# A change to a kernel

A Trainium2 kernel in raw Bass. Each change is traced through the code before it is run; then its result is given, and at the end why.

## The inputs

From the reference program:

~~~python
kernel_name = 'mk_xattn_ffn_d1_seqx_r8_4ef74f'
~~~

The reference program's inputs, by name, type and shape:

~~~text
x: float32 [32, 128, 128]
ctx_1024: float32 [32, 128, 128]
mask_BxS2_bf1: bool [32, 128]
L0_xattn_Wq: float32 [128, 128]
L0_xattn_Wkv: float32 [256, 128]
L0_xattn_Wc: float32 [128, 128]
L0_ffn_router_w: float32 [8, 128]
L0_ffn_w1: float32 [8, 512, 128]
L0_ffn_b1: float32 [8, 512]
L0_ffn_w2: float32 [8, 128, 512]
L0_ffn_b2: float32 [8, 128]
~~~

## The kernel

This version passes the check below. Parts that the changes do not touch are left out, as marked.

~~~python
import math
from contextlib import ExitStack
import concourse.bass as bass
from concourse import mybir
F32 = mybir.dt.float32
BF16 = mybir.dt.bfloat16
U8 = mybir.dt.uint8
I32 = mybir.dt.int32
U32 = mybir.dt.uint32
ALU = mybir.AluOpType
ACT = mybir.ActivationFunctionType
AX = mybir.AxisListType
P = 128
BATCH, SEQ, D = 32, 128, 128
HEADS = 16
HD = D // HEADS
PAIRS = HEADS // 2
GB = 4
GROUPS = BATCH // GB
GT = GB * SEQ
EPS = 1e-5
EXPERTS, FF = 8, 512
FC = FF // P
HALF = P // 2
SLOT = 2 * HD
# ... lines 26 to 30 left out
SLOTS = 8
# ... lines 32 to 41 left out
RING = 3
# ... lines 43 to 61 left out
VW = 16
# ... lines 63 to 73 left out
def bf16_parts(value):
    import numpy as np
    rest, parts = np.float32(value), []
    for _ in range(3):
        bits = np.array(rest, np.float32).view(np.uint32)
        top = np.array((int(bits) & 0xFFFF0000), np.uint32).view(np.float32)
        parts.append(float(top))
        rest = np.float32(rest - top)
    return parts
def xattn_ffn(nc, x, ctx_t, mask, mask_t, wq_t, wkv_t, wc_t, router_t, w1_t, b1, w2_t, b2, out):
    stack = ExitStack()
    with stack:
        def sb(name, shape, dt=F32):
            return stack.enter_context(nc.sbuf_tensor(name, shape, dt))
        def ps(name, shape, dt=F32):
            return stack.enter_context(nc.psum_tensor(name, shape, dt))
        def sem(name):
            return stack.enter_context(nc.semaphore(name))
        xw = sb("xw", [P, BATCH, WIDE])
        xs = xw[:, :, 0:D]
        logits = xw[:, :, D:WIDE]
        x_t = sb("x_t", [P, GT])
        mask_rows8 = sb("mask_rows8", [GROUPS, GT], U8)
        mask_rows = sb("mask_rows", [GROUPS, GT], BF16)
        mask_cols8 = sb("mask_cols8", [P, BATCH], U8)
        mask_cols = sb("mask_cols", [P, BATCH])
# ... lines 100 to 102 left out
        wkv_sb = sb("wkv_sb", [P, 2 * D])
        wc_wide = sb("wc_wide", [P, WIDE])
        ident_wide = sb("ident_wide", [P, WIDE])
        wc_sb, ident = wc_wide[:, 0:D], ident_wide[:, 0:P]
        ident_b = sb("ident_b", [P, P], BF16)
# ... lines 108 to 113 stand in the diff
            sb(name, [P, BATCH]) for name in ("rstd", "var_eps", "qscale", "mean_diff", "moment_sum", "diff_sq"))
        moments2 = sb("moments2", [P, BATCH, 2])
        rstd2, var_eps2, offset = (sb(name, [P, BATCH]) for name in ("rstd2", "var_eps2", "offset"))
        minus_half = sb("minus_half", [P, 1])
        euler = sb("euler", [P, 1])
        zero = sb("zero", [P, 1])
        xq = sb("xq", [P, GB, D])
        xq_t = sb("xq_t", [P, GT])
        qpart = [sb(f"qpart{i}", [P, GT], BF16) for i in range(3)]
        kpart = [sb(f"kpart{i}", [P, GT], BF16) for i in range(3)]
        krest, qrest = sb("krest", [P, GT]), sb("qrest", [P, GT])
        SW = PAIRS * GT // 2
        stacks = sb("stacks", [P, 2 * RING * SW])
        kstack = [stacks[:, (2 * i) * SW:(2 * i + 1) * SW].bitcast(BF16).rearrange("p (i t) -> p i t", i=PAIRS)
                  for i in range(RING)]
        qstack = [stacks[:, (2 * i + 1) * SW:(2 * i + 2) * SW].bitcast(BF16).rearrange("p (i t) -> p i t", i=PAIRS)
                  for i in range(RING)]
# ... lines 131 to 136 left out
        key_terms, query_terms = (t[0:GROUPS, :].bitcast(BF16)[:, 0:SLOTS * GT].rearrange("g (s t) -> g s t", s=SLOTS)
                                  for t in probs)
        values = [sb(f"values{i}", [P, GB, HEADS, 2 * VW]) for i in range(2)]
        values_at = [t[:].rearrange("p b (i h) c -> p (b i) (h c)", h=2).rearrange("p x (f w) -> p x f w", w=VW)[:, :, 0:4:3, :]
                     for t in values]
        denom = sb("denom", [P, HEADS])
        attn_t = sb("attn_t", [P, 2, SEQ])
        y = sb("y", [P, HEADS, HD])
# ... lines 145 to 156 left out
        before = sb("before", [P, P], BF16)
# ... lines 158 to 164 left out
        row_i = [sb(f"row_i{i}", [P, TOPK, GB], U32) for i in range(RR)]
# ... lines 166 to 172 left out
        def carve(region):
            at = [0]
            def take(words):
                at[0] += words
                assert at[0] <= region.shape[1], (at[0], region.shape)
                return region[:, at[0] - words:at[0]]
            return take
        take = carve(stacks[:])
        found = [take(BATCH * D).rearrange("p (b d) -> p b d", b=BATCH) for _ in range(TOPK)]
        assert 2 * BATCH * D == 4 * SW
# ... lines 183 to 203 left out
        prep = ps("prep", [P, GT])
        tail = ps("tail", [P, GT])
        heads = ps("heads", [P, GT])
        feed = ps("feed", [P, GT])
        shift_ps = prep[:].bitcast(BF16)[0:2 * 4 * PAIRS, 6 * SEQ:7 * SEQ]
        heads_ps = heads[:, 0:2 * SEQ].rearrange("p (h c) -> p h c", c=VW)
        first_total_ps, total_ps = feed[:, GT - EXPERTS:GT], tail[:, GT - EXPERTS:GT]
        rank_ps = [(tail if r == ROUND - 1 else feed)[:, 0:GB * EXPERTS] for r in range(ROUND)]
        proj_ps = prep[:, PROJ:PROJ + WIDE]
        up_ps = [smax[i][:].rearrange("p i q -> p (i q)") for i in range(2)]
        down_ps = [sexp[i][:].rearrange("p i q -> p (i q)")[:, 0:D] for i in range(2)]
        xg_ps = [prep[:, 0:P], heads[:, 0:P]]
        key_terms_d = nc.dram_tensor("key_terms_d", [GROUPS, 2, SLOTS, GT], BF16, kind="Internal").ap()
        query_terms_d = nc.dram_tensor("query_terms_d", [GROUPS, 2, SLOTS, GT], BF16, kind="Internal").ap()
        mask_d = nc.dram_tensor("mask_d", [GROUPS, GT], BF16, kind="Internal").ap()
# ... lines 219 to 225 stand in the diff
        router_loaded = sem("router_loaded")
        xt_turned = sem("xt_turned")
        xt_copied = sem("xt_copied")
        router_centred = sem("router_centred")
        router_set = sem("router_set")
        router_through = sem("router_through")
# ... lines 232 to 238 stand in the diff
        k_loaded = sem("k_loaded")
        q_loaded = sem("q_loaded")
        shift_loaded = [sem(f"shift_loaded{i}") for i in range(2)]
        ident_zero = sem("ident_zero")
        ident_made = sem("ident_made")
        pow_set = sem("pow_set")
# ... lines 245 to 251 stand in the diff
        wq_centred = sem("wq_centred")
        wq_copied = sem("wq_copied")
        values_zero = sem("values_zero")
        values_set = sem("values_set")
        ln_stats = sem("ln_stats")
# ... lines 257 to 259 left out
        ln_scale = sem("ln_scale")
        ctx_masked = sem("ctx_masked")
# ... lines 262 to 266 left out
        k_done = sem("k_done")
        k_split = sem("k_split")
# ... lines 269 to 319 left out
        y_gated = sem("y_gated")
        y_sent = [sem(f"y_sent{i}") for i in range(TRING)]
        found_loaded = [sem(f"found_loaded{i}") for i in range(GROUPS)]
        found_added = sem("found_added")
# ... lines 324 to 334 stand in the diff
        def routed(eng, r, n):
            eng.wait_ge(route_steps[r % RR], ROUTE_STEPS * (r // RR) + n)
        def batches(r):
            return slice(GB * r, GB * (r + 1))
        def rows_gone(eng, r):
            eng.wait_ge(rows_sent[r % RR], 16 * TOPK * GB * (r // RR + 1))
# ... lines 341 to 355 left out
        def table_values(engine, row, t, high):
            return nc.values_load_multi_w_load_instructions(row[0:1, t:min(t + BULK, FIRST if t < FIRST else TILES)], engines=(engine,),
                                                            min_val=0, max_val=high,
                                                            skip_runtime_bounds_check_because="counts of at most TOKENS rows bound it")[1]
        found_d = result_d.rearrange("(k p b) d -> k p b d", k=TOPK, b=BATCH)
# ... lines 361 to 373 stand in the diff
                if g:
                    sp.wait_ge(terms_loaded, 32 * g)
                for tile, terms in ((kstack[g % RING], key_terms_d), (qstack[g % RING], query_terms_d)):
                    src = terms[g].rearrange("h s t -> (h s) t").rearrange("s (o t) -> s o t", o=1)
                    sp.dma_start(tile[SIDE::SLOTS], src.to_broadcast([2 * SLOTS, PAIRS, GT])).then_inc(terms_loaded, 16)
            def load_part(g, part, side):
                if side == "k":
                    sp.wait_ge(k_split, 4 * g + (1, 3, 4)[part])
                    tile, parts, src, landed = kstack[g % RING], K_PARTS, kpart[part], k_loaded
                else:
                    sp.wait_ge(q_split, 4 * g + (1, 3, 4)[part])
                    tile, parts, src, landed = qstack[g % RING], Q_PARTS, qpart[part], q_loaded
                for slot in range(len(parts)):
                    if parts[slot] == part:
                        sp.dma_start(tile[slot::SLOTS], src[:]).then_inc(landed, 16)
            def load_shift(n):
# ... lines 390 to 422 stand in the diff
                    load_terms(g)
                    load_part(g, 0, "k")
                g = feeding(s, 4)
                if g is not None:
                    load_part(g, 1, "k")
                    load_part(g, 2, "k")
                g = feeding(s, 3)
                if g is not None:
                    load_part(g, 0, "q")
                g = feeding(s, 2)
                if g is not None:
                    load_part(g, 1, "q")
# ... lines 435 to 445 stand in the diff
                if s == 13:
                    sp.dma_start(b2_sb[:], b2.to_broadcast([P, EXPERTS * D])).then_inc(bias_loaded, 16)
                if s == 17:
                    sp.wait_ge(consts_made, PAD_CONSTS)
                    sp.dma_start(dispatch_d[EXPERTS * REGION:, :], pad_row[:]).then_inc(idle_rows_stored, 16)
            def load_tile(t, r, at):
                if t >= TRING:
                    sp.wait_ge(y_sent[r], ring_count(t - TRING, r))
                sp.dma_start(xg[r], dispatch_d[bass.ds(at, P), :]).then_inc(xg_loaded[r], 16)
# ... lines 455 to 458 left out
            def store_pad(at):
                sp.dma_start(dispatch_d[bass.ds(at, P), :], pad_row[:]).then_inc(pads_sent, 16)
# ... lines 461 to 468 left out
            for t in range(TILES):
                if t == PADS_AT:
                    sp.wait_ge(table_steps, PADS_STEP)
                    pads = nc.values_load_multi_w_load_instructions(last_row_i[0:1, 0:EXPERTS], engines=(mybir.EngineType.SP,), min_val=0,
                                                                    max_val=EXPERTS * REGION - P,
                                                                    skip_runtime_bounds_check_because="counts of at most TOKENS rows bound it")[1]
# ... lines 475 to 488 left out
            def store_out(g):
                part = slice(GB * g, GB * (g + 1))
                sp.wait_ge(found_added, 2 * (g + 1))
                sp.dma_start(out[:, part, :], xs[:, part, :]).then_inc(out_stored, 16)
# ... lines 493 to 496 left out
            for g in range(FIRST_GROUPS, GROUPS):
                part = slice(GB * g, GB * (g + 1))
# ... lines 499 to 504 left out
        def _(pool):
            nc.gpsimd.memset(ident[:], 0.0).then_inc(ident_zero, 1)
            nc.gpsimd.memset(ident_b[:], 0.0).then_inc(ident_zero, 1)
            nc.gpsimd.memset(centre[:], -1.0 / D).then_inc(ident_zero, 1)
            pool.wait_ge(ident_zero, 3)
            for m, fill in ((ident, 1.0), (centre, 1.0 - 1.0 / D), (ident_b, 1.0)):
                nc.gpsimd.affine_select(out=m[:], in_=m[:], compare_op=ALU.not_equal, fill=fill, base=0,
                                        pattern=[[-1, P]], channel_multiplier=1).then_inc(ident_made, 1)
# ... lines 513 to 526 stand in the diff
                pool.wait_ge(ln_var, part + 1)
# ... lines 528 to 538 stand in the diff
                scale = qscale[:, part].rearrange("p (b o) -> p b o", o=1).to_broadcast([P, GB, D])
                nc.gpsimd.tensor_tensor(xq[:], xs[:, part, :], scale, ALU.mult).then_inc(xq_ready, 1)
            def split_low(g, rest, parts, split):
                pool.wait_ge(split, 4 * g + 3)
                nc.gpsimd.tensor_tensor(parts[2][:], rest[:], parts[1][:], ALU.subtract).then_inc(split, 1)
            def split_shift(n):
                whole, high = shift4[n % 2], high4[n % 2]
                if n >= 2:
                    pool.wait_ge(shift_turned, n - 1)
                pool.wait_ge(max_taken, UNITS * (n + 1))
# ... lines 549 to 573 stand in the diff
                nc.gpsimd.iota(first_row_i[:], [[REGION, EXPERTS]], base=0, channel_multiplier=0).then_inc(iotas_made, 1)
                nc.gpsimd.iota(tile_lim_i[:], [[P - 1, 2], [P, TOKENS // P]], base=0, channel_multiplier=0).then_inc(iotas_made, 1)
                nc.gpsimd.iota(tile_no_i[:], [[1, FIRST]], base=0, channel_multiplier=0).then_inc(iotas_made, 1)
                nc.gpsimd.memset(ones_b[:], 1.0).then_inc(ranks_set, 1)
                nc.gpsimd.memset(before[:], 1.0).then_inc(before_set, 1)
# ... lines 579 to 582 left out
            def row_scale(r):
                at = batches(r)
                pool.wait_ge(ln2_var, r + 1)
                nc.gpsimd.tensor_tensor(rstd2[:, at], var_eps2[:, at],
                                        minus_half[:].to_broadcast([P, GB]), ALU.pow).then_inc(ln2_rstd, 1)
                pool.wait_ge(ln2_rstd, r + 1)
                pool.wait_ge(ln2_minus, r + 1)
                nc.gpsimd.tensor_tensor(offset[:, at], moments2[:, at, 0], rstd2[:, at], ALU.mult).then_inc(offset_made, 1)
# ... lines 591 to 599 left out
            def scale_gap(r):
                routed(pool, r, GAP_STEP)
                pool.wait_ge(ln2_rstd, r + 1)
                nc.gpsimd.tensor_tensor(scaled_gap[r % RR][:], gap[r % RR][:], rstd2[:, batches(r)], ALU.mult).then_inc(gap_scaled, 1)
            def share_ratio(r):
                pool.wait_ge(gap_scaled, r + 1)
                nc.gpsimd.tensor_tensor(ratio[r % RR][:], euler[:].to_broadcast([P, GB]), scaled_gap[r % RR][:], ALU.pow).then_inc(ratio_done, 1)
# ... lines 607 to 622 left out
            def send_next(r):
                if sent[r] == 0:
                    send_ready(r)
                send_row(r, sent[r])
                sent[r] += 1
# ... lines 628 to 639 stand in the diff
                g = feeding(s, 6)
                if g is not None:
                    scale_rows(g)
                g = feeding(s, 5)
                if g is not None:
                    split_low(g, krest, kpart, k_split)
# ... lines 646 to 684 left out
            def store_tile(t, r, first=False):
# ... lines 686 to 689 left out
                nc.gpsimd.indirect_dma_start(
                    out=result_d, out_offset=bass.IndirectOffsetOnAxis(ap=xg[r][:, D + 1:D + 2].bitcast(U32), axis=0),
                    in_=y_out[r][:], in_offset=None, bounds_check=TOPK * TOKENS - 1,
                    oob_is_err=False).then_inc(y_sent[r], 16)
            for t in range(TILES):
                store_tile(t, t % TRING, t == 0)
                between(t)
# ... lines 697 to 704 stand in the diff
                act.wait_ge(k_done, g + 1)
                if g:
                    act.wait_ge(k_loaded, 16 * PART_DMAS * g)
                nc.scalar.activation(kpart[0][:], bank[:], ACT.Copy).then_inc(k_split, 1)
            def split_k_rest(g):
                act.wait_ge(k_split, 4 * g + 2)
                nc.scalar.activation(kpart[1][:], krest[:], ACT.Copy).then_inc(k_split, 1)
# ... lines 712 to 724 left out
            def copy_v(g):
                act.wait_ge(v_done, g + 1)
                act.wait_ge(values_set, min(g, 1) + 1)
                if g >= 2:
                    act.wait_ge(attn_done, GB * (g - 1))
                nc.scalar.activation(values_at[g % 2][:, :, :, 0:HD],
                                     feed[:].rearrange("p (x h d) -> p x h d", h=2, d=HD), ACT.Copy).then_inc(v_copied, 1)
# ... lines 732 to 743 left out
            def copy_attn(n):
# ... lines 745 to 747 left out
                nc.scalar.activation(attn_t[:].rearrange("p c q -> p (c q)"), tail[:, 0:2 * SEQ], ACT.Copy).then_inc(attn_copied, 1)
# ... lines 749 to 763 left out
            def norm_row(r, b):
# ... lines 765 to 769 left out
                nc.scalar.activation(rows_out[r % RR][:, b, 0, 0:D], xs[:, n, :], ACT.Identity, bias=offset[:, n:n + 1],
# ... lines 771 to 777 left out
                nc.scalar.activation(rows[:, :, 1, 0:D], rows[:, :, 0, 0:D], ACT.Copy).then_inc(rows_copied, 1)
            act.wait_ge(wq_centred, 1)
            nc.scalar.activation(wq_c[:], heads[:, 0:D], ACT.Copy).then_inc(wq_copied, 1)
            split_k(0, feed)
            copy_xqt(0, prep)
# ... lines 783 to 795 stand in the diff
                if g is not None:
                    split_k(g, feed)
                g = feeding(s, 5)
                if g is not None:
                    copy_xqt(g, feed)
# ... lines 801 to 829 left out
                if g is not None:
                    split_q(g, feed)
# ... lines 832 to 856 left out
            def load_found(t):
# ... lines 858 to 861 left out
                part = slice(GB * g, GB * (g + 1))
# ... lines 863 to 876 left out
        def _(pe):
            def project_k(g, bank):
                pe.wait_ge(ctx_masked, g + 1)
                nc.tensor.matmul(bank[:], wkv_sb[:, 0:D], ctx_m[g % 2][:], start=True, stop=True).then_inc(k_done, 1)
# ... lines 881 to 888 left out
            def project_v(g):
                ctx_ready(pe, g)
                for b in range(GB):
                    last = nc.tensor.matmul(feed[:, b * D:(b + 1) * D], ctx_sb[g % RING][:, b * SEQ:(b + 1) * SEQ],
                                            wkv_sb[:, D:2 * D], start=True, stop=True)
                last.then_inc(v_done, 1)
            def max_pair(n, u, i):
                m, hp = u // 2, u % 2
                rows, ks = slice(HALF * hp, HALF * (hp + 1)), slice(n % GB * SEQ, (n % GB + 1) * SEQ)
                g = n // GB % RING
                return nc.tensor.matmul(smax[hp][:, i, :], qstack[g][rows, 4 * m + i, ks], kstack[g][rows, 4 * m + i, ks],
                                        start=True, stop=True)
            def exp_pair(n, u, i):
                m, hp = u // 2, 1 - u % 2
                rows, ks = slice(HALF * hp, HALF * (hp + 1)), slice(n % GB * SEQ, (n % GB + 1) * SEQ)
                g = n // GB % RING
# ... lines 905 to 927 left out
            def attend(n):
# ... lines 929 to 932 left out
                for c in range(2):
                    for hp in range(2):
                        for j in range(4):
                            h = 2 * (4 * c + j) + hp
                            last = nc.tensor.matmul(tail[32 * j:32 * (j + 1), c * SEQ:(c + 1) * SEQ],
                                                    values[n // GB % 2][:, n % GB, h, :],
                                                    probs[n % 2][:, h * SEQ:(h + 1) * SEQ], start=hp == 0, stop=hp == 1)
                last.then_inc(attn_done, 1)
            def turn_x(g, n):
                pe.wait_ge(y_ready, n)
                for b in range(GB):
                    last = nc.tensor.transpose(heads[:, b * SEQ:(b + 1) * SEQ], xs[:, GB * g + b, :], ident)
# ... lines 945 to 963 left out
            def rank(r):
# ... lines 965 to 971 left out
                nc.tensor.matmul(rank_ps[r], ones_b[:],
                                 carry[:, r, :].rearrange("p (o e) -> p o e", o=1).to_broadcast([P, GB, EXPERTS]),
# ... lines 974 to 986 left out
            pe.wait_ge(kv_loaded, 16)
            project_k(0, feed)
# ... lines 989 to 991 left out
            project_k(1, tail)
            turn_xq(1, heads)
            project_q(1, heads)
            for s in range(LAST_SLOT + 1):
# ... lines 996 to 1005 left out
                if g is not None:
                    pe.wait_ge(v_copied, g - 1)
                    project_k(g, feed)
                g = feeding(s, 5)
                if g is not None:
                    pe.wait_ge(k_split, 4 * g + 2)
                    turn_xq(g, feed)
# ... lines 1013 to 1023 left out
                if 0 <= a < BATCH:
                    if a == 0:
                        pe.wait_ge(k_split, 6)
# ... lines 1027 to 1035 left out
                if g is not None:
                    project_q(g, feed)
                if s % GB == 1 and s // GB < GROUPS:
                    g = s // GB
                    pe.wait_ge(q_split, 4 * min(g + 1, GROUPS - 1) + 2)
                    if g == 0:
                        pe.wait_ge(k_split, 2)
# ... lines 1043 to 1103 left out
                if t == FIRST:
                    pe.wait_ge(table_steps, TABLE_STEPS)
                if t and bulk_at(t):
                    experts = table_values(mybir.EngineType.PE, expert_of, t, EXPERTS - 1)
                between(t)
# ... lines 1109 to 1117 stand in the diff
                for n in range(first, end):
                    nc.vector.bn_stats(stats[:, n, :], xs[:, n, :]).then_inc(ln_stats, 1)
            def row_moments(part):
                at = slice(*LN_PARTS[part])
                dve.wait_ge(ln_stats, at.stop)
                nc.vector.tensor_tensor(mean_diff[:, at], stats[:, at, 1], stats[:, at, 4], ALU.subtract).then_inc(ln_moments, 1)
                nc.vector.tensor_tensor(moment_sum[:, at], stats[:, at, 2], stats[:, at, 5], ALU.add).then_inc(ln_moments, 1)
                dve.wait_ge(ln_moments, 4 * part + 2)
                nc.vector.scalar_tensor_tensor(out=diff_sq[:, at], in0=mean_diff[:, at], scalar=0.25, in1=mean_diff[:, at],
                                               op0=ALU.mult, op1=ALU.mult).then_inc(ln_moments, 1)
                nc.vector.tensor_scalar(moment_sum[:, at], moment_sum[:, at], 1.0 / D, EPS,
                                        ALU.mult, ALU.add).then_inc(ln_moments, 1)
                dve.wait_ge(ln_moments, 4 * part + 4)
                nc.vector.tensor_tensor(var_eps[:, at], moment_sum[:, at], diff_sq[:, at], ALU.add).then_inc(ln_var, 1)
            def split_rest(g, bank, rest, parts, split):
                dve.wait_ge(split, 4 * g + 1)
                nc.vector.tensor_tensor(rest[:], bank[:], parts[0][:], ALU.subtract).then_inc(split, 1)
# ... lines 1135 to 1143 left out
            def normalise(n):
                dve.wait_ge(heads_done, n + 1)
                nc.vector.reciprocal(denom[:], heads_ps[:, :, HD]).then_inc(denom_done, 1)
# ... lines 1147 to 1149 left out
                nc.vector.tensor_tensor(y[:], heads_ps[:, :, 0:HD],
                                        denom[:].rearrange("p (h o) -> p h o", o=1).to_broadcast([P, HEADS, HD]),
                                        ALU.mult).then_inc(y_ready, 1)
            def row_stats2(n):
                dve.wait_ge(resid_done, n + 1)
                nc.vector.bn_stats(stats2[:, n, :], xs[:, n, :]).then_inc(ln2_stats, 1)
# ... lines 1156 to 1158 left out
            def row_var2(r):
                at = batches(r)
                dve.wait_ge(ln2_moments, at.stop)
                nc.vector.tensor_scalar(moments2[:, at, 0], moments2[:, at, 0], -1.0, None, ALU.mult).then_inc(ln2_minus, 1)
                nc.vector.tensor_scalar(var_eps2[:, at], moments2[:, at, 1], EPS, None, ALU.add).then_inc(ln2_var, 1)
            def ids():
                return iota8[:].rearrange("p (o e) -> p o e", o=1).to_broadcast([P, GB, EXPERTS])
            def wide(t, r):
                return t[r % RR][:].rearrange("p (b o) -> p b o", o=1).to_broadcast([P, GB, EXPERTS])
# ... lines 1168 to 1178 left out
            def mark_number(r, k):
                i = r % RR
                routed(dve, r, (2, 8)[k])
                nc.vector.scalar_tensor_tensor(out=tmp8[i][:], in0=tmp8[i][:], scalar=-float(EXPERTS), in1=ids(),
                                               op0=ALU.mult, op1=ALU.add).then_inc(route_steps[i], 1)
# ... lines 1184 to 1187 left out
            def choose(r, k):
                i = r % RR
                routed(dve, r, (4, 10)[k])
                nc.vector.scalar_tensor_tensor(out=chosen[i][:, k], in0=ids(), scalar=-float(EXPERTS), in1=wide(index, r),
                                               op0=ALU.add, op1=ALU.is_equal).then_inc(route_steps[i], 1)
            def mask_first(r):
                i = r % RR
                routed(dve, r, 5)
                nc.vector.scalar_tensor_tensor(out=masked[i][:], in0=chosen[i][:, 0], scalar=-3.0e38, in1=logits[:, batches(r), :],
                                               op0=ALU.mult, op1=ALU.add).then_inc(route_steps[i], 1)
# ... lines 1198 to 1213 left out
            def row_ranks(r):
                i = r % RR
                dve.wait_ge(ranks_done, r + 1)
                nc.vector.tensor_tensor(tmp8[i][:], rank_ps[r].rearrange("p (b e) -> p b e", b=GB),
                                        first_row[:].rearrange("p (o e) -> p o e", o=1).to_broadcast([P, GB, EXPERTS]),
                                        ALU.add).then_inc(route_steps[i], 1)
            def row_terms(r):
# ... lines 1221 to 1223 left out
                ranks = tmp8[i][:].rearrange("p (o b) e -> p o (b e)", o=1).to_broadcast([P, TOPK, GB * EXPERTS])
                nc.vector.tensor_tensor(both, both, ranks, ALU.mult).then_inc(route_steps[i], 1)
# ... lines 1226 to 1244 left out
            def share_second(r):
                i = r % RR
                routed(dve, r, ROUTE_STEPS - 1)
                nc.vector.tensor_tensor(rows_out[i][:, :, 1, D], rows_out[i][:, :, 0, D], ratio[i][:], ALU.mult).then_inc(route_steps[i], 1)
            steps = [0]
# ... lines 1250 to 1276 stand in the diff
            def const(ins):
                consts[0] += 1
                ins.then_inc(consts_made, 1)
                dve.wait_ge(consts_made, consts[0])
            table = [0]
# ... lines 1282 to 1285 left out
            def spread(t, n):
                return t.rearrange("p (e o) -> p e o", o=1).to_broadcast([1, t.shape[1], n])
            def by_tile(t, n):
                return t.rearrange("p (o e) -> p o e", o=1).to_broadcast([1, n, t.shape[1]])
# ... lines 1290 to 1297 left out
            def table_first(part):
# ... lines 1299 to 1307 left out
                if part == 1:
# ... lines 1309 to 1311 left out
                    link(nc.vector.tensor_scalar(earlier, earlier, -1.0, float(FIRST), ALU.mult, ALU.add))
                    link(nc.vector.scalar_tensor_tensor(out=done, in0=earlier, scalar=0.0, in1=whole, op0=ALU.max, op1=ALU.min))
                if part == 2:
                    link(nc.vector.tensor_scalar(steps_at[:, 0:EXPERTS], whole, -float(P), float(REGION), ALU.mult, ALU.add))
# ... lines 1316 to 1318 left out
                    link(nc.vector.tensor_tensor(first(passed2), first(passed), by_tile(steps_at[:, 0:EXPERTS], FIRST), ALU.mult))
                    link(nc.vector.tensor_reduce(start_f, first(passed2), AX.X, ALU.add))
                    link(nc.vector.scalar_tensor_tensor(out=start_of[:, 0:FIRST], in0=tile_no, scalar=float(P), in1=start_f,
                                                        op0=ALU.mult, op1=ALU.add))
                    assert table[0] == FIRST_STEPS, table[0]
            for s in range(LAST_SLOT + 1):
                m, a, p = s, s - LAG - 1, s - LAG - 2
                if m < BATCH:
# ... lines 1327 to 1333 stand in the diff
                    const(nc.vector.memset(carry[:, 0, :], 0.0))
                    const(nc.vector.memset(pad_row[:], 0.0))
                    const(nc.vector.memset(pad_row[:, D + 1:D + 2].bitcast(I32), DROPPED))
                    assert consts[0] == PAD_CONSTS
# ... lines 1338 to 1348 left out
                if g is not None:
                    split_rest(g, feed, qrest, qpart, q_split)
# ... lines 1351 to 1372 left out
                if g is not None:
                    split_rest(g, feed, krest, kpart, k_split)
# ... lines 1375 to 1421 left out
                    share_first(r)
                    share_second(r)
                if s == LAST_SLOT - 4:
                    dve.wait_ge(sexp_done, UNITS * FIRST_BATCHES)
                    const(nc.vector.tensor_copy(tile_lim, tile_lim_i[:]))
# ... lines 1427 to 1442 stand in the diff
                row_moments2(BATCH - 1)
                mark_equal(r, 0)
                row_var2(r)
                mark_number(r, 0)
# ... lines 1447 to 1474 left out
            def norm_rows(r):
                dve.wait_ge(offset_made, r + 1)
                rows_gone(dve, r - RR)
                for b in range(GB):
                    n = GB * r + b
                    nc.vector.tensor_scalar(rows_out[r % RR][:, b, 0, 0:D], xs[:, n, :], rstd2[:, n:n + 1], offset[:, n:n + 1],
                                            ALU.mult, ALU.add).then_inc(rows_normed, 1)
            def table_second(part):
# ... lines 1483 to 1488 left out
                if part == 1:
                    link(nc.vector.tensor_tensor(over[:, :, 0, :], spread(count, TOKENS // P),
                                                 tile_lim[:, 0:TOKENS // P].rearrange("p (o j) -> p o j", o=1).to_broadcast([1, EXPERTS, TOKENS // P]),
# ... lines 1492 to 1494 left out
                if part == 2:
                    link(nc.vector.tensor_tensor(tiles_of[:, EXPERTS:], ceil_new, floor_ceil[:, :, 0], ALU.subtract))
                    link(nc.vector.scalar_tensor_tensor(out=first_at[:, 0:EXPERTS], in0=done, scalar=float(P), in1=first_row[0:1, :],
                                                        op0=ALU.mult, op1=ALU.add))
                    link(nc.vector.scalar_tensor_tensor(out=first_at[:, EXPERTS:2 * EXPERTS], in0=floor_ceil[:, :, 0], scalar=float(P),
                                                        in1=first_row[0:1, :], op0=ALU.mult, op1=ALU.add))
                if part == 3:
                    link(nc.vector.memset(first_at[:, 2 * EXPERTS:], float(EXPERTS * REGION)))
# ... lines 1503 to 1510 left out
                if part == 6:
                    link(nc.vector.scalar_tensor_tensor(out=steps_at, in0=tiles_of, scalar=-float(P), in1=steps_at,
                                                        op0=ALU.mult, op1=ALU.add))
                    link(nc.vector.tensor_tensor(rest(passed), spread(tile_no[:, 0:REST], 2 * EXPERTS), by_tile(ends[0], REST), ALU.is_ge))
                if part == 7:
                    link(nc.vector.tensor_reduce(expert_f[:, 0:REST], rest(passed), AX.X, ALU.add))
                    link(nc.vector.tensor_tensor(rest(passed2), rest(passed), by_tile(steps_at, REST), ALU.mult))
                    link(nc.vector.tensor_reduce(start_f[:, 0:REST], rest(passed2), AX.X, ALU.add))
                if part == 8:
                    link(nc.vector.scalar_tensor_tensor(out=start_f[:, 0:REST], in0=tile_no[:, 0:REST], scalar=float(P), in1=start_f[:, 0:REST],
                                                        op0=ALU.mult, op1=ALU.add))
                    link(nc.vector.tensor_scalar(start_of[:, FIRST:], start_f[:, 0:REST], first_at[:, 0:1], float(EXPERTS * REGION),
                                                 ALU.add, ALU.min))
                    link(nc.vector.tensor_scalar(start_f[:, 0:REST], expert_f[:, 0:REST], float(EXPERTS), float(EXPERTS), ALU.is_ge, ALU.mult))
                if part == 9:
                    link(nc.vector.tensor_tensor(expert_f[:, 0:REST], expert_f[:, 0:REST], start_f[:, 0:REST], ALU.subtract))
                    link(nc.vector.tensor_scalar(expert_of[:, FIRST:], expert_f[:, 0:REST], float(EXPERTS - 1), None, ALU.min))
                    assert table[0] == TABLE_STEPS, table[0]
            def add_found(g):
                part = slice(GB * g, GB * (g + 1))
                dve.wait_ge(found_loaded[g], 32)
                for k in range(TOPK):
                    nc.vector.tensor_tensor(xs[:, part, :], xs[:, part, :], found[k][:, part, :], ALU.add).then_inc(found_added, 1)
                    if not k:
                        dve.wait_ge(found_added, 2 * g + 1)
            def add_bias(t, i, e):
# ... lines 1537 to 1539 left out
                bias = b1_cols[:, bass.ds(e * FC, FC)].rearrange("p (c o) -> p c o", o=1).to_broadcast([P, FC, P])
# ... lines 1541 to 1564 left out
def kernel(x, ctx_1024, mask_BxS2_bf1, L0_xattn_Wq, L0_xattn_Wkv, L0_xattn_Wc, L0_ffn_router_w, L0_ffn_w1, L0_ffn_b1,
# ... lines 1566 to 1572 left out
    def pair_columns(w_t):
        return w_t.reshape(D, PAIRS, 2, HD).transpose(0, 2, 3, 1).reshape(D, D)
    x, ctx = np.asarray(x), np.asarray(ctx_1024)
    mask = np.asarray(mask_BxS2_bf1).view(np.uint8)
    wkv_t = np.asarray(L0_xattn_Wkv).T
    arrays = {
        "x": lay(x.transpose(1, 0, 2)),
        "ctx_t": lay(ctx.transpose(2, 0, 1).reshape(D, BATCH * SEQ)),
        "mask": lay(mask.reshape(GROUPS, GT)),
        "mask_t": lay(mask.T),
        "wq_t": lay(pair_columns(np.asarray(L0_xattn_Wq).T)),
        "wkv_t": lay(np.concatenate([pair_columns(wkv_t[:, :D]), wkv_t[:, D:]], axis=1)),
# ... lines 1585 to 1592 left out
    args = [nc.dram_tensor(f"{name}_dram", a.shape, mb.dt.from_np(a.dtype), kind="ExternalInput").ap()
# ... lines 1594 to 1598 left out
~~~

## The check

Each version is built for the chip and then run in the instruction-level simulator with its race detector on. The run must end, and the outputs must be finite and agree with the reference within bounds. A version can fail by a data race, a semaphore race, a deadlock, NaN or inf, wrong values, a read of memory that it has not written, or a refusal by the build. The simulator fills memory that was never written with NaN and refuses most reads of bytes that still belong to an earlier tile.

## Change 1, to the kernel above

~~~diff
--- before.py
+++ after.py
@@ -108,6 +108,7 @@
         ctx_sb = [sb(f"ctx{i}", [P, GT]) for i in range(RING)]
         kmask = [sb(f"kmask{i}", [P, GT], BF16) for i in range(RING)]
         kmask8 = [sb(f"kmask8_{i}", [P, GT], U8) for i in range(2)]
+        no_rows = sb("no_rows", [2 * SLOTS, GT])
         ctx_m = [sb(f"ctx_m{i}", [P, GT]) for i in range(2)]
         stats, stats2 = (sb(name, [P, BATCH, 6]) for name in ("stats", "stats2"))
         rstd, var_eps, qscale, mean_diff, moment_sum, diff_sq = (
@@ -219,7 +220,8 @@
         dispatch_d = nc.dram_tensor("dispatch_d", [EXPERTS * REGION + P, ROW], F32, kind="Internal").ap()
         result_d = nc.dram_tensor("result_d", [TOPK * TOKENS, D], F32, kind="Internal").ap()
         masks_loaded = sem("masks_loaded")
-        x_loaded = [sem(f"x_loaded{i}") for i in range(4)]
+        mask_cols_loaded = sem("mask_cols_loaded")
+        x_loaded = [sem(f"x_loaded{i}") for i in range(5)]
         kv_loaded = sem("kv_loaded")
         q_weights_loaded = sem("q_weights_loaded")
         out_weights_loaded = sem("out_weights_loaded")
@@ -232,7 +234,8 @@
         wide_set = sem("wide_set")
         mask_prep = sem("mask_prep")
         mask_stored = sem("mask_stored")
-        kmask_cast = sem("kmask_cast")
+        no_rows_set = sem("no_rows_set")
+        zero_rows = sem("zero_rows")
         terms_stored = sem("terms_stored")
         ctx_loaded = [sem(f"ctx_loaded{i}") for i in range(RING)]
         terms_loaded = sem("terms_loaded")
@@ -245,7 +248,6 @@
         iotas_made = sem("iotas_made")
         before_set = sem("before_set")
         ranks_set = sem("ranks_set")
-        cleared = sem("cleared")
         shift_cleared = sem("shift_cleared")
         terms_cleared = sem("terms_cleared")
         centre_set = sem("centre_set")
@@ -324,11 +326,13 @@
         out_stored = sem("out_stored")
         assert EXPERTS == GROUPS
         neg = bf16_parts(-1e9)
-        LN_PARTS = ((0, GB), (GB, 2 * GB), (2 * GB, 4 * GB), (4 * GB, BATCH))
+        LN_PARTS = ((0, GB), (GB, 2 * GB), (2 * GB, 3 * GB), (3 * GB, 4 * GB), (4 * GB, BATCH))
         MASK_STEPS = 8
         def ctx_ready(eng, g):
             eng.wait_ge(ctx_loaded[g % RING], 32 * (g // RING + 1))
         def stack_ready(eng, g):
+            if g < 2:
+                eng.wait_ge(zero_rows, 16 * (g + 1))
             eng.wait_ge(terms_loaded, 32 * (g + 1))
             eng.wait_ge(k_loaded, 16 * PART_DMAS * (g + 1))
             eng.wait_ge(q_loaded, 16 * PART_DMAS * (g + 1))
@@ -361,13 +365,15 @@
         block = stack.enter_context(nc.Block())
         @block.sync
         def _(sp):
-            sp.dma_start(xs[:, 0:GB, :], x[:, 0:GB, :]).then_inc(x_loaded[0], 16)
-            sp.dma_start(mask_rows8[:], mask).then_inc(masks_loaded, 16)
-            sp.dma_start(mask_cols8[:], mask_t).then_inc(masks_loaded, 16)
+            def load_x(part):
+                at = slice(*LN_PARTS[part])
+                sp.dma_start(xs[:, at, :], x[:, at, :]).then_inc(x_loaded[part], 16)
+            def load_kmask(g):
+                to, of = (kmask8[g], mask) if g < 2 else (kmask[g % RING], mask_d)
+                sp.dma_start(to[:], of[g:g + 1, :].to_broadcast([P, GT])).then_inc(ctx_loaded[g % RING], 16)
             def load_ctx(g):
                 sp.dma_start(ctx_sb[g % RING][:], ctx_t[:, g * GT:(g + 1) * GT]).then_inc(ctx_loaded[g % RING], 16)
-                to, of = (kmask8[g], mask) if g < 2 else (kmask[g % RING], mask_d)
-                sp.dma_start(to[:], of[g:g + 1, :].to_broadcast([P, GT])).then_inc(ctx_loaded[g % RING], 16)
+                load_kmask(g)
             def load_terms(g):
                 if g >= RING:
                     sp.wait_ge(sexp_done, UNITS * GB * (g - RING + 1))
@@ -390,33 +396,33 @@
                 sp.wait_ge(shift_copied, n + 1)
                 rows = qstack[n // GB % RING][SIDE::2 * SLOTS]
                 sp.dma_start(rows[:, :, n % GB * SEQ:(n % GB + 1) * SEQ], shift_t[n % 2][:]).then_inc(shift_loaded[n % 2], 16)
-            load_ctx(0)
-            sp.dma_start(xs[:, GB:2 * GB, :], x[:, GB:2 * GB, :]).then_inc(x_loaded[1], 16)
+            load_x(0)
+            load_kmask(0)
+            sp.dma_start(mask_rows8[:], mask).then_inc(masks_loaded, 16)
+            load_x(1)
             load_ctx(1)
+            load_x(2)
             sp.wait_ge(mask_prep, MASK_STEPS)
             for h in range(2):
                 sp.dma_start(key_terms_d[:, h], key_terms).then_inc(terms_stored, 16)
                 sp.dma_start(query_terms_d[:, h], query_terms).then_inc(terms_stored, 16)
-            sp.dma_start(mask_d, mask_rows[:]).then_inc(mask_stored, 16)
-            sp.wait_ge(cleared, 1)
-            load_part(0, 0, "k")
-            load_part(0, 1, "k")
-            load_part(0, 2, "k")
+            for part in range(3):
+                load_part(0, part, "k")
             sp.wait_ge(terms_stored, 64)
             load_terms(0)
-            sp.dma_start(xs[:, 2 * GB:4 * GB, :], x[:, 2 * GB:4 * GB, :]).then_inc(x_loaded[2], 16)
             for part in range(3):
                 load_part(0, part, "q")
-            sp.wait_ge(cleared, 2)
+            sp.dma_start(mask_d, mask_rows[:]).then_inc(mask_stored, 16)
             load_terms(1)
-            for part in range(3):
-                load_part(1, part, "k")
             sp.wait_ge(mask_stored, 16)
             load_ctx(2)
             for part in range(3):
+                load_part(1, part, "k")
+            zero_to = stacks[SLOTS - 1::SLOTS, 2 * SW:].rearrange("p (o c) -> p o c", c=GT)
+            sp.dma_start(zero_to, no_rows[:].rearrange("p (o c) -> p o c", o=1).to_broadcast([2 * SLOTS, zero_to.shape[1], GT])).then_inc(
+                zero_rows, 16)
+            for part in range(3):
                 load_part(1, part, "q")
-            sp.dma_start(xs[:, 4 * GB:, :], x[:, 4 * GB:, :]).then_inc(x_loaded[3], 16)
-            sp.wait_ge(cleared, RING)
             for s in range(BATCH + 1):
                 g = feeding(s, 5)
                 if g is not None:
@@ -435,11 +441,13 @@
                     load_part(g, 2, "q")
                 if s:
                     load_shift(s - 1)
+                if s in (1, 2):
+                    load_x(s + 2)
                 g = feeding(s, 10)
                 if g is not None and g >= RING:
                     sp.wait_ge(v_done, g - RING + 1)
                     load_ctx(g)
-                if s % GB == 0 and s // GB < EXPERTS:
+                if s % GB == GB - 1:
                     sp.dma_start(w2_sb[:, s // GB:s // GB + 1], w2_t[:, s // GB:s // GB + 1]).then_inc(w2_loaded, 16)
                 if s == 9:
                     sp.dma_start(b1_cols[:], b1.rearrange("o (c p) -> p (o c)", p=P), allow_slow_non_contiguous=True).then_inc(bias_loaded, 16)
@@ -513,14 +521,12 @@
             nc.gpsimd.memset(minus_half[:], -0.5).then_inc(pow_set, 1)
             nc.gpsimd.memset(zero[:], 0.0).then_inc(pow_set, 1)
             nc.gpsimd.memset(euler[:], math.e).then_inc(pow_set, 1)
+            nc.gpsimd.memset(query_terms, 0.0).then_inc(terms_cleared, 1)
             pool.wait_ge(pow_set, 3)
-            def clear_stack(i):
-                nc.gpsimd.memset(stacks[:, 2 * i * SW:2 * (i + 1) * SW].bitcast(U32), 0).then_inc(cleared, 1)
             def mask_ctx(g):
                 ctx_ready(pool, g)
-                pool.wait_ge(kmask_cast, min(g, 1) + 1)
-                if g >= 2:
-                    pool.wait_ge(k_done, g - 1)
+                pool.wait_ge(k_done, g - 1)
+                pool.wait_ge(ctx_masked, g)
                 nc.gpsimd.tensor_tensor(ctx_m[g % 2][:], ctx_sb[g % RING][:], kmask[g % RING][:], ALU.mult).then_inc(ctx_masked, 1)
             def query_scale(part):
                 first, end = LN_PARTS[part]
@@ -528,11 +534,11 @@
                 nc.gpsimd.tensor_tensor(rstd[:, first:end], var_eps[:, first:end],
                                         minus_half[:].to_broadcast([P, end - first]), ALU.pow).then_inc(ln_rstd, 1)
                 pool.wait_ge(ln_rstd, part + 1)
-                pool.wait_ge(mask_prep, 2)
+                pool.wait_ge(mask_prep, 1)
                 nc.gpsimd.tensor_tensor(qscale[:, first:end], rstd[:, first:end], mask_cols[:, first:end],
                                         ALU.mult).then_inc(ln_scale, 1)
             def scale_rows(g):
-                pool.wait_ge(ln_scale, (1, 2, 3, 3, 4, 4, 4, 4)[g])
+                pool.wait_ge(ln_scale, min(g, 4) + 1)
                 if g:
                     pool.wait_ge(xqt_done, g)
                 part = slice(GB * g, GB * (g + 1))
@@ -549,25 +555,20 @@
                 nc.gpsimd.tensor_tensor(whole[:, :, 1, :], whole[:, :, 0, :], high[:, :, 0, :], ALU.subtract).then_inc(shift_split, 1)
                 pool.wait_ge(shift_split, 2 * n + 1)
                 nc.gpsimd.tensor_tensor(whole[:, :, 2, :], whole[:, :, 1, :], high[:, :, 1, :], ALU.subtract).then_inc(shift_split, 1)
-            clear_stack(0)
-            mask_ctx(0)
+            def prepare_values(i):
+                nc.gpsimd.memset(values[i][:], 0.0).then_inc(values_zero, 1)
+                pool.wait_ge(values_zero, i + 1)
+                nc.gpsimd.memset(values_at[i][:, :, :, HD:HD + 1], 1.0).then_inc(values_set, 1)
             query_scale(0)
             scale_rows(0)
+            query_scale(1)
             split_low(0, krest, kpart, k_split)
-            query_scale(1)
-            mask_ctx(1)
             scale_rows(1)
             split_low(0, qrest, qpart, q_split)
-            clear_stack(1)
+            prepare_values(0)
             split_low(1, krest, kpart, k_split)
-            clear_stack(2)
-            nc.gpsimd.memset(values[0][:], 0.0).then_inc(values_zero, 1)
-            pool.wait_ge(values_zero, 1)
-            nc.gpsimd.memset(values_at[0][:, :, :, HD:HD + 1], 1.0).then_inc(values_set, 1)
+            query_scale(2)
             split_low(1, qrest, qpart, q_split)
-            nc.gpsimd.memset(values[1][:], 0.0).then_inc(values_zero, 1)
-            pool.wait_ge(values_zero, 2)
-            nc.gpsimd.memset(values_at[1][:, :, :, HD:HD + 1], 1.0).then_inc(values_set, 1)
             def constants():
                 nc.gpsimd.iota(iota_i[:], [[1, EXPERTS]], base=EXPERTS, channel_multiplier=0).then_inc(iotas_made, 1)
                 nc.gpsimd.iota(place_i[:], [[TOKENS, TOPK], [1, BATCH]], base=0, channel_multiplier=BATCH).then_inc(iotas_made, 1)
@@ -628,12 +629,12 @@
             for s in range(LAST_SLOT + 1):
                 if 0 < s <= BATCH:
                     split_shift(s - 1)
-                if s == 0:
-                    query_scale(2)
-                if s == 3:
+                if s == 4:
+                    prepare_values(1)
+                if s == 6:
                     constants()
-                if s == 6:
-                    query_scale(3)
+                if s in (5, 8):
+                    query_scale(3 if s == 5 else 4)
                 g = feeding(s, 7)
                 if g is not None:
                     mask_ctx(g)
@@ -697,8 +698,14 @@
             assert all(sent[r] == TOPK * GB for r in range(ROUND))
         @block.scalar
         def _(act):
+            act.dma_start(ctx_sb[0][:], ctx_t[:, 0:GT]).then_inc(ctx_loaded[0], 16)
+            act.dma_start(mask_cols8[:], mask_t).then_inc(mask_cols_loaded, 16)
+            act.dma_start(wkv_sb[:], wkv_t).then_inc(kv_loaded, 16)
             act.dma_start(wq_sb[:], wq_t).then_inc(q_weights_loaded, 16)
-            act.dma_start(wkv_sb[:], wkv_t).then_inc(kv_loaded, 16)
+            act.wait_ge(no_rows_set, 1)
+            zero_to = stacks[SLOTS - 1::SLOTS, 0:2 * SW].rearrange("p (o c) -> p o c", c=GT)
+            act.dma_start(zero_to, no_rows[:].rearrange("p (o c) -> p o c", o=1).to_broadcast([2 * SLOTS, zero_to.shape[1], GT])).then_inc(
+                zero_rows, 16)
             act.dma_start(wc_sb, wc_t).then_inc(out_weights_loaded, 16)
             act.dma_start(router_sb[:], router_t).then_inc(router_loaded, 16)
             def split_k(g, bank):
@@ -783,13 +790,15 @@
             split_k_rest(0)
             split_q(0, prep)
             split_q_rest(0)
+            split_k(1, tail)
             copy_xqt(1, heads)
-            split_k(1, tail)
             split_k_rest(1)
             split_q(1, heads)
             split_q_rest(1)
             for s in range(LAST_SLOT + 1):
                 e, a, p = s - LAG, s - LAG - 1, s - LAG - 2
+                if e == 0:
+                    act.wait_ge(terms_stored, 64)
                 if 0 <= e < BATCH:
                     exp(e, 0)
                 g = feeding(s, 6)
@@ -1109,9 +1118,9 @@
             down(TILES - 1, (TILES - 1) % 2, experts[in_bulk(TILES - 1)])
         @block.vector
         def _(dve):
+            nc.vector.memset(no_rows[:], 0.0).then_inc(no_rows_set, 1)
             nc.vector.memset(key_terms[:, 0:5:2, :], 1.0).then_inc(terms_cleared, 1)
             nc.vector.memset(key_terms[:, 6:8, :], 0.0).then_inc(terms_cleared, 1)
-            nc.vector.memset(query_terms, 0.0).then_inc(terms_cleared, 1)
             for i in range(2):
                 nc.vector.memset(shift[i][:], 0.0).then_inc(shift_cleared, 1)
             def row_stats(first, end):
@@ -1250,27 +1259,33 @@
             def step(ins):
                 steps[0] += 1
                 ins.then_inc(mask_prep, 1)
-            def cast_kmask(g):
+            def mask_first_ctx(g):
                 ctx_ready(dve, g)
-                nc.vector.tensor_copy(kmask[g][:], kmask8[g][:]).then_inc(kmask_cast, 1)
+                if g:
+                    dve.wait_ge(ctx_masked, g)
+                nc.vector.tensor_tensor(ctx_m[g][:], ctx_sb[g][:], kmask8[g][:], ALU.mult).then_inc(ctx_masked, 1)
+            dve.wait_ge(mask_cols_loaded, 16)
+            step(nc.vector.tensor_scalar(mask_cols[:], mask_cols8[:], float(HD) ** -0.5, None, ALU.mult))
             dve.wait_ge(x_loaded[0], 16)
             row_stats(0, GB)
             row_moments(0)
-            cast_kmask(0)
-            dve.wait_ge(masks_loaded, 32)
+            mask_first_ctx(0)
+            dve.wait_ge(masks_loaded, 16)
             step(nc.vector.tensor_copy(mask_rows[:], mask_rows8[:]))
-            step(nc.vector.tensor_scalar(mask_cols[:], mask_cols8[:], float(HD) ** -0.5, None, ALU.mult))
-            dve.wait_ge(mask_prep, 1)
+            dve.wait_ge(mask_prep, 2)
             dve.wait_ge(terms_cleared, 3)
             for s in range(3):
                 step(nc.vector.tensor_scalar(key_terms[:, 2 * s + 1, :], mask_rows[:], -neg[s], neg[s], ALU.mult, ALU.add))
                 step(nc.vector.tensor_copy(query_terms[:, 2 * s + 1, :], mask_rows[:]))
             assert steps[0] == MASK_STEPS
-            cast_kmask(1)
-            split_rest(0, feed, krest, kpart, k_split)
             dve.wait_ge(x_loaded[1], 16)
             row_stats(GB, 2 * GB)
             row_moments(1)
+            split_rest(0, feed, krest, kpart, k_split)
+            mask_first_ctx(1)
+            dve.wait_ge(x_loaded[2], 16)
+            row_stats(2 * GB, 3 * GB)
+            row_moments(2)
             split_rest(0, prep, qrest, qpart, q_split)
             split_rest(1, tail, krest, kpart, k_split)
             consts = [0]
@@ -1327,7 +1342,7 @@
                     take_max(m, 0)
                 if s == 0:
                     split_rest(1, heads, qrest, qpart, q_split)
-                if s == 5:
+                if s == 7:
                     dve.wait_ge(iotas_made, 5)
                     const(nc.vector.tensor_copy(first_row[:], first_row_i[:]))
                     const(nc.vector.tensor_copy(iota8[:], iota_i[:]))
@@ -1427,16 +1442,16 @@
                     const(nc.vector.tensor_copy(tile_no, tile_no_i[:]))
                 if LAST_SLOT - 3 <= s < LAST_SLOT:
                     table_first(s - LAST_SLOT + 3)
-                if s == 0:
-                    dve.wait_ge(x_loaded[2], 16)
-                    row_stats(2 * GB, 4 * GB)
-                    row_moments(2)
-                if s in (1, 2, 3, 4):
-                    if s == 1:
-                        dve.wait_ge(x_loaded[3], 16)
-                    row_stats(GB * (s + 3), GB * (s + 4))
-                    if s == 4:
-                        row_moments(3)
+                if s == 4:
+                    dve.wait_ge(x_loaded[3], 16)
+                    row_stats(3 * GB, 4 * GB)
+                    row_moments(3)
+                if s in (5, 6, 7):
+                    if s == 5:
+                        dve.wait_ge(x_loaded[4], 16)
+                    row_stats((16, 22, 27)[s - 5], (22, 27, 32)[s - 5])
+                    if s == 7:
+                        row_moments(4)
             def route_last(r):
                 row_stats2(BATCH - 1)
                 top_of(r, 0)
~~~

### Trace

**Step 1. The hunks in order.**
- A new SBUF tile `no_rows` [16, 512] F32 is added.
- `masks_loaded` loses the column mask to `mask_cols_loaded`, and `x_loaded` grows to 5.
- `kmask_cast` and `cleared` go. `no_rows_set` and `zero_rows` come.
- `LN_PARTS` has 5 parts, and `stack_ready` waits on `zero_rows` for g < 2.
- SP: the prologue is reordered. The x parts go through `load_x`, a zero DMA covers stacks 1 and 2, late x loads sit at s = 1, 2, and w2 loads at s % 4 == 3.
- Pool: `query_terms` memset is added, stack clears are gone, `mask_ctx` serves only g >= 2, and `prepare_values`, `constants` and `query_scale` move.
- ACT: loads ctx 0, the column mask and wkv, and zeroes stack 0. `split_k(1)` now precedes `copy_xqt(1)`, and a `terms_stored` wait is added at e == 0.
- DVE: memsets `no_rows`, masks ctx 0 and 1 itself, and moves stats and constants.

**Step 2. Shapes of the zero DMAs.** SW = 8 * 512 / 2 = 2048 words. ACT's target is `stacks[7::8, 0:4096]`, 16 rows, viewed as [16, 8, 512]. SP's target is columns 4096 to 12288, viewed as [16, 16, 512]. The source is `no_rows` [16, 512] broadcast in the middle, so counts agree. The partition is dim 0 on both sides. A repeated source is allowed, and each destination element is named once.

**Step 3. Are all previously cleared rows still written?** Parts fill `tile[slot::SLOTS]` and terms fill `tile[SIDE::SLOTS]`. The new DMA fills only slot 7. The lengths of `K_PARTS` and `Q_PARTS` and the value of SIDE are left out. Six parts with SIDE = 6 would leave exactly slot 7, but the printed lines neither confirm nor deny it.

**Step 4. Who writes `no_rows` before it is read?** The DVE memset increments `no_rows_set`, and ACT waits for 1. SP does not wait on it directly. SP has passed `mask_prep` >= 8, whose steps run on DVE after the memset. SP also waits `k_split` >= 8, part of which comes from ACT after its `no_rows_set` wait. That orders the read.

**Step 5. The `mask_prep` count.** The column mask makes 1, `mask_rows` makes 2, and the loop adds 6, for 8 = MASK_STEPS. Pool's wait for 1 covers `mask_cols`, and DVE's wait for 2 covers `mask_rows`. `terms_cleared` gets two DVE increments and one from Pool, so the wait for 3 needs them all. `masks_loaded` has one DMA and a wait of 16.

**Step 6. `ctx_loaded[0]`.** ACT adds 16 for ctx and SP adds 16 for the mask; the wait is 32, which is both in full. The next use is g = 3, behind `v_done` >= 1. `ctx_masked` rises to 1 and 2 on DVE and from 3 on Pool. `mask_ctx(2)` waits for 2 first, so the increments are ordered. `ctx_m[0]` is reused only after `k_done` >= 1. `kmask[0]` is first needed at g = 3, where SP loads it from `mask_d`, long after `mask_stored`.

**Step 7. Deadlock in the prologue?** DVE needs `x_loaded[0]`, ctx 0, the masks and Pool's early memset. All of those are issued before SP's wait on `mask_prep`. DVE then takes `x_loaded[1]`, `k_split` 1, ctx 1 and `x_loaded[2]`, and SP has also issued the loads among these already. ACT's `split_k(1)` waits for `k_loaded` of group 0. SP loads those after `k_split` 4, which Pool gives in `split_low(0)`. Before that, Pool waits only for `ln_var` 2, which DVE gives before its first `split_rest`. PE computes `project_k(1, tail)` before `turn_xq(1)`, which suits ACT's new order. No cycle appears.

**Step 8. Layer-norm parts.** `row_stats` covers 0-4, 4-8, 8-12, 12-16, 16-22, 22-27 and 27-32 without a gap. Pool needs `ln_scale` 3 for g = 2, 4 for g = 3, and 5 for g >= 4. `query_scale(3)` runs at Pool s = 5 and `query_scale(4)` at s = 8. If `feeding(s, 6)` names the group starting six slots later, groups 3 and 4 fall at s = 6 and 10, after them. DVE gives parts 3 and 4 at s = 4 and 7. The loads at SP s = 1, 2 precede these.

**Step 9. Values and constants.** PE projects v for g = 1 at s = 5 and Pool prepares `values[1]` at s = 4, needing only the maxima through batch 3. That fits. Pool makes the iotas at s = 6 and DVE takes them at s = 7. The first routing use is in omitted lines. w2 loads run at s = 3, 7, ..., 31, eight in all.

**Step 10. `zero_rows`: which increments meet each wait?** The lines are `eng.wait_ge(zero_rows, 16 * (g + 1))`, one ACT DMA with +16 (stack 0), and one SP DMA with +16 (stacks 1 and 2). For g = 0 the wait is 16. Must stack 0's DMA supply all 16? Only if SP's DMA is ordered after ACT's completion or after the wait. Before its zero DMA, SP waits for `mask_prep` 8, `terms_stored` 64, `terms_loaded` 32, `mask_stored` 16, and `k_split` and `q_split` values. Those reach ACT's instructions after the issue of its DMA, never after its completion. No printed line waits on `zero_rows` outside `stack_ready`.

**Step 11. Can both DMAs be in flight at the group 0 wait?** SP's needs `k_split` 8, which needs ACT's `split_k(1)`, DVE's `split_rest(1)` and Pool's `split_low(1)`. None of these needs PE to have passed `stack_ready(0)`. The Trainium skill's DMA page says each engine's completion adds 1 independently, and that two DMAs in flight on one semaphore can fill each other's count. So 16 can be reached by SP's increments, or by a mix, with stack 0's zero rows unfinished. The neighbouring `terms_loaded` avoids this with `sp.wait_ge(terms_loaded, 32 * g)`, and `k_loaded` through ACT's wait before the next split. `zero_rows` has no such line.

**Step 12. The g = 1 wait.** It asks for 32, which needs both DMAs, so it also covers stack 2. Only the g = 0 wait is ambiguous.

**Step 13. Weighing.** Values on the usual schedule should be right, since ACT's DMA is issued early. Slot coverage and the routing constants rest on unseen lines but look consistent. The forecast is a semaphore race on `zero_rows`: the wait for 16 can be met by either of two unordered DMAs. The accompanying unordered access to stack 0 is the same fault seen through memory and ranks second.

Verdict before the run: it fails with a semaphore race (chance of passing: 24 in 100).

### Result

The version failed with a semaphore race.

~~~text
SemaphoreRace: SP (I-101) increments semaphore 120:zero_rows from 16 to 32 and is not ordered after PE (I-4097)'s wait for it >= 16, which can be met by Activation (I-2650) (incremented it to 16) and also by this update: on hardware the wait may pass after either.
~~~

## Trying a fix

Steps 10 and 11 found it: PE's `zero_rows` wait for 16 is group 0's in `stack_ready`; Activation's I-2650 zeroes stack 0, SP's I-101 stacks 1 and 2. SP must issue only after ACT's 16; waiting there needs no extra semaphore and keeps both printed targets.

~~~diff
--- before.py
+++ after.py
@@ -419,4 +419,5 @@
             for part in range(3):
                 load_part(1, part, "k")
+            sp.wait_ge(zero_rows, 16)
             zero_to = stacks[SLOTS - 1::SLOTS, 2 * SW:].rearrange("p (o c) -> p o c", c=GT)
             sp.dma_start(zero_to, no_rows[:].rearrange("p (o c) -> p o c", o=1).to_broadcast([2 * SLOTS, zero_to.shape[1], GT])).then_inc(
~~~

Only ACT's DMA can now supply the first 16, so SP's later increments follow everything the group 0 wait counted, and 32 still means both transfers. The new wait cannot close a cycle: ACT's DMA needs only `no_rows_set`, which DVE gives first. The main risk is a fault that this race hid, such as another row left unwritten, a reordered routing constant or a left-out wait that no longer matches the new order. Chance of passing: 77 in 100.

The patched version passed the check.

The pass confirms that the race on `zero_rows` is gone and that no fault behind it shows in the simulator; the patched version was not run on a chip. It cures the fault. "SP must issue only after ACT's 16" is too strong: issue after PE's wait, or one semaphore per DMA, would also do. The patch gives up the overlap of the two zero transfers and holds back SP's later loads too.

## Why change 1 failed

The deciding rule is that, when a wait counts a DMA's increment, an uncounted increment is safe only when it is ordered after the wait, or after the increments that the wait counted. The Trainium skill's DMA page adds that transfers in flight on one semaphore can fill each other's count. Before the change Pool cleared the stacks, and SP waited for `cleared` before loading each one. A chip is exposed too: PE could read stack 0's slot-7 rows before the zeros land. Stale data there was not run, and is unlikely while ACT's DMA is issued much earlier.

The trace in hindsight. The forecast was right, and steps 10 and 11 decided it. Step 7 is false in "ACT's `split_k(1)` waits for `k_loaded` of group 0. SP loads those after `k_split` 4": the three parts are loaded after `k_split` 1, 3 and 4, in turn. Its "Pool waits only for `ln_var` 2" is also too narrow: `query_scale` waits for `mask_prep` 1 as well, and `split_low(0)` itself waits for `k_split` 3. Neither wait closes a cycle, so the absence of a cycle stands. Step 9's "needing only the maxima through batch 3" is too narrow in the same way: at s = 4 Pool first runs `split_shift(3)`, which waits for `shift_turned` 2 as well as for those maxima. The patched version's pass settles, for the simulator, the doubts left on omitted lines in step 3 (slot coverage), step 8 (`feeding`) and step 9 (routing use). Step 13's second fault, the unordered access to stack 0, goes with SP's added wait, since PE's wait for 16 now stands for ACT's DMA.

To carry over. When several DMAs, from one queue or from several, count on one semaphore, check that every wait below the total, or else the completion of the DMAs it counts, is ordered before the later DMA's issue; otherwise add such an order, raise the wait to the total, or give each DMA its own semaphore.
